# A change to a kernel

A Trainium2 kernel in raw Bass. Each change is traced through the code before it is run; then its result is given, and at the end why.

## The inputs

From the reference program:

~~~python
kernel_name = 'mk_metaformer_d2_conv_nhwc768_r4_6e9143'
~~~

The reference program's inputs, by name, type and shape:

~~~text
x: float32 [8, 16, 16, 192]
L0_conv_w_qkv: float32 [576, 192]
L0_conv_b_qkv: float32 [576]
L0_conv_w_proj: float32 [192, 192]
L0_conv_b_proj: float32 [192]
L0_ffn_Wg: float32 [32, 192]
L0_ffn_e_bias: float32 [32]
L0_ffn_W_gate_up: float32 [32, 192, 928]
L0_ffn_W_down: float32 [32, 464, 192]
L0_ffn_Wsg: float32 [192, 928]
L0_ffn_Wsu: float32 [192, 928]
L0_ffn_Wsd: float32 [928, 192]
L1_conv_Wq: float32 [192, 192]
L1_conv_bq: float32 [192]
L1_conv_Wk: float32 [192, 192]
L1_conv_bk: float32 [192]
L1_conv_Wv: float32 [192, 192]
L1_conv_bv: float32 [192]
L1_conv_Wo: float32 [192, 192]
L1_conv_bo: float32 [192]
L1_ffn_norm1_w: float32 [192]
L1_ffn_w_qkv: float32 [192, 288]
L1_ffn_w_out: float32 [192, 192]
L1_ffn_norm2_w: float32 [192]
L1_ffn_w_router: float32 [192, 16]
L1_ffn_w_gate_up: float32 [16, 192, 768]
L1_ffn_w_down: float32 [16, 384, 192]
~~~

## The kernel

This version passes the check below. Parts that the changes do not touch are left out, as marked.

~~~python
from contextlib import ExitStack
import numpy as np
import concourse.bass as bass
from concourse import mybir
P = 128
B, IMG, C = 8, 16, 192
NT = B * IMG * IMG // P
# ... lines 8 to 14 stand in the diff
DC0 = 4
DP0 = I0 // DC0
SC = IS0 // DP0
E1, FF, NKV = 16, 384, 3
REP = NH // NKV
DC1 = FF // P
NSORT = 2 * TOK // P + E1
KW0 = 11 * IMG
# ... lines 23 to 28 stand in the diff
U32 = mybir.dt.uint32
ALU = mybir.AluOpType
ACT = mybir.ActivationFunctionType
AX = mybir.AxisListType.X
CF = {}
CB = {}
def _lay(table, items):
    at = 0
# ... lines 37 to 40 left out
NCF = _lay(CF, [("ident", P), ("iota_slot", CAP), ("iota_tok", P), ("cos", 2 * HD), ("sin", 2 * HD),
                ("tiles", 16), ("sorted", NSORT), ("half", 2), ("neg", 6), ("back", 1)])
NCB = _lay(CB, [("identb", P), ("tri", P), ("ones", P), ("mask_n", 4 * KW0), ("mask_w", 512),
                ("mask_c0", 512), ("mask_c1", 512), ("tokinfo", 6)])
def constants():
# ... lines 46 to 48 left out
    def put(arr, table, name, val):
        at, n = table[name]
# ... lines 51 to 59 left out
    put(f, CF, "tiles", np.arange(16) * P)
# ... lines 61 to 104 left out
def build(nc, d, out):
    ctx = ExitStack()
    with ctx:
        def sb(name, shape, dt=F32):
            return ctx.enter_context(nc.sbuf_tensor(name, shape, dt))
        def sem(name):
            return ctx.enter_context(nc.semaphore(name))
        cf = sb("cf", [P, NCF])
        cb = sb("cb", [P, NCB], BF16)
        def cst(name):
            at, n = CF[name]
            return cf[:, at:at + n]
        def cstb(name, off=0, n=None):
            at, m = CB[name]
            return cb[:, at + off:at + off + (n if n is not None else m - off)]
        ident = cst("ident")
        x_all = sb("x_all", [P, NT, C])
        m_all = sb("m_all", [P, NT, C])
# ... lines 123 to 145 stand in the diff
                start = high[0]
            else:
                start = low[0]
# ... lines 149 to 166 stand in the diff
        probs = carve(3 * 512, True).rearrange("p (b k) -> p b k", b=3)
        probsT = carve(2 * 512, True).rearrange("p (b k) -> p b k", b=2)
        o_sb = carve(2 * C, True).rearrange("p (t c) -> p t c", t=2)
        row0 = carve(2 * (C + E0), True).rearrange("p (t c) -> p t c", t=2)
# ... lines 171 to 175 left out
        hT = hT_words[0:DP0, :].rearrange("p (c t) -> p c t", c=SC)
# ... lines 177 to 200 left out
        h_sb = h_words[:, :].rearrange("p (r f) -> p r f", r=2)
# ... lines 202 to 205 left out
        qk = hTs_words[:, 0:4 * NH * HD].rearrange("p (r e) -> p r e", e=HD)
        xs_words = sb("xs_words", [P, 2 * C])
        xs = xs_words[:, :].rearrange("p (r c) -> p r c", r=2)
# ... lines 209 to 215 stand in the diff
        counts = sb("counts", [P, 6, E1])
        cmp = sb("cmp", [P, E1, 16])
        cmp2 = sb("cmp2", [P, NSORT, E1])
# ... lines 219 to 221 left out
        tile_e = sb("tile_e", [P, NSORT])
        tile_ei = sb("tile_ei", [P, NSORT], I32)
        BK = [ctx.enter_context(nc.psum_tensor(f"bank{j}", [P, 512], F32)) for j in range(8)]
        S0, S1, T0, T1, O0, O1, M0, M1 = BK
        SCORE, PT, OB, COMB = [S0, S1, M0, M1], [T0, T1], [O0, O1], [T0, M1]
        GATE = [T0, T1, O0, O1, S0, S1]
        def gate_act(c):
            return probs[0:DP0, (c % 6) // 2, (c % 2) * 256:(c % 2) * 256 + 256]
        rows0 = nc.dram_tensor("rows0", [TOK, C + E0], F32)
        sorted_x = nc.dram_tensor("sorted_x", [NSORT * P, C], F32)
        sorted_y = nc.dram_tensor("sorted_y", [NSORT * P, C], F32)
        rows0_t = rows0[:, :].rearrange("(i t p) c -> i p t c", t=2, p=P)
        S = {}
        def s(name):
            if name not in S:
                S[name] = sem(name)
            return S[name]
# ... lines 239 to 243 left out
        def psem(name):
            return s(f"att_{name}")
# ... lines 246 to 251 left out
        def await_(eng, a, name, i, k):
            eng.wait_ge(psem(name), count(a, name, i, k))
# ... lines 254 to 294 left out
        def head_groups(a):
# ... lines 296 to 298 left out
            order = []
# ... lines 300 to 306 left out
        def split_qk(a, i, link):
            nq, nk = 2 * NH, 2 * qk_rows(a, 0)[2]
            f = qk[:, 0:nq + nk, :]
            def part(side, at, n=1, step=1):
                r0, rows = ((0, nq), (nq, nk), (0, nq + nk))[side]
# ... lines 312 to 314 left out
            def first():
# ... lines 316 to 334 left out
        def transpose_qk(pe, a, i):
            await_(pe, a, "parts", i, 1)
            for is_k, h0, heads, bank in head_groups(a):
                for h in range(heads):
                    for t in range(2):
                        q0, k0, _ = qk_rows(a, t)
# ... lines 341 to 344 left out
        def attention_pe(pe, a, i, routed=None, extra={}):
            def scores(u):
# ... lines 347 to 357 left out
                bank = SCORE[u % 4]
# ... lines 359 to 364 left out
            def transposes(u):
                t, heads, k0, kw, pieces, _ = a.groups[u]
# ... lines 367 to 378 left out
            def pv(u):
                t, heads, k0, kw, pieces, _ = a.groups[u]
# ... lines 381 to 395 left out
                ins.then_inc(psem("pv"), 1)
            for u in range(a.n + 3):
# ... lines 398 to 403 left out
                if u >= 3:
# ... lines 405 to 419 stand in the diff
            def copy_pt(u):
                _, heads, _, _, pieces, _ = a.groups[u]
# ... lines 422 to 427 left out
                ins.then_inc(psem("ptd"), 1)
            def normalise(t):
# ... lines 430 to 432 left out
                nc.vector.tensor_tensor(o_sb[:, t, :].rearrange("p (h e) -> p h e", e=HD), ov[:, :, 0:HD],
                                        rden[:, t, :].unsqueeze(2).to_broadcast([P, NH, HD]), ALU.mult)\
                    .then_inc(psem("norm"), 1)
            for u in range(a.n + 4):
                if u < a.n:
                    _, heads, _, kw, _, _ = a.groups[u]
                    await_(dve, a, "scores", i, u + 1)
                    g = len(heads)
                    nc.vector.tensor_reduce(neg_max[:, u % 4, 0:g],
                                            SCORE[u % 4][:, 0:g * kw].rearrange("p (g k) -> p g k", g=g),
                                            AX, ALU.max, negate=True).then_inc(psem("max"), 1)
# ... lines 444 to 450 left out
        def attention_act(act, a, i, before={}):
            for u in range(a.n + 2):
                if u in before:
                    before[u]()
                if u < a.n:
                    _, heads, _, kw, _, _ = a.groups[u]
# ... lines 457 to 463 left out
                    ins.then_inc(psem("exp"), 1)
                if u >= 2 and u % 2 == 1:
                    v = u - 2
                    _, heads, _, _, pieces, _ = a.groups[v]
# ... lines 468 to 471 left out
                    for c, (_, n, _) in enumerate(pieces):
                        ins = nc.scalar.activation(probsT[0:n, v % 2, c * w:(c + 1) * w], PT[v % 2][0:n, c * w:(c + 1) * w],
# ... lines 474 to 480 stand in the diff
                await_(act, a, "qkT", i, n + 1)
                nc.scalar.activation(qkT[:, h0:h0 + heads, :].rearrange("p h t -> p (h t)"),
                                     bank[:, :].bitcast(BF16)[:, 0:heads * 256], ACT.Copy,
                                     scale=float(HD) ** -0.5).then_inc(psem("qkTa"), 1)
            return [lambda n=n, g=g: step(n, *g[1:]) for n, g in enumerate(head_groups(a)) if not g[0]]
        def qk_copies_dve(dve, a, i):
            def step(n, h0, heads, bank):
                await_(dve, a, "qkT", i, n + 1)
# ... lines 489 to 519 stand in the diff
                await_(dve, a, "qkv", i, t + 1)
                nc.vector.tensor_tensor(qk.rearrange("p (s t h) e -> p s t (h e)", s=2, t=2)[:, :, t, :],
                                        bank[:, 0:2 * C].rearrange("p (s n) -> p s n", s=2),
                                        brow[:, 0:2 * C].rearrange("p (s n) -> p s n", s=2), ALU.add)\
                    .then_inc(psem("read"), 1)
            await_(dve, a, "qkv", i, 3)
# ... lines 526 to 531 left out
            ins.then_inc(psem("v"), 1)
        def turns(eng, n, body, first=0):
# ... lines 534 to 553 left out
        def ln_apply(dst, i):
            for t in range(2):
                ins = nc.vector.tensor_scalar(dst[:, t, 0:C], tile_x(i, t), mean_var[:, t, 0:1], rstd[:, t:t + 1],
                                              ALU.subtract, ALU.mult)
            return ins
# ... lines 559 to 573 stand in the diff
            sp.dma_start(x_all[:, 0:2, :], x_d[:, 0:2, :]).then_inc(s("x0_loaded"), 16)
            sp.dma_start(cf[:, :], d["cf"]).then_inc(s("cf_loaded"), 16)
            sp.dma_start(wqkv[:, :, :], chunked(d["L0_conv_w_qkv"])).then_inc(s("wqkv_loaded"), 16)
            sp.dma_start(brow[:, :], d["brow0"]).then_inc(s("wqkv_loaded"), 16)
# ... lines 578 to 592 stand in the diff
                             (norm_w, d["norm_w"]), (wr1, chunked(d["L1_ffn_w_router"]))):
                sp.dma_start(dst[:, :, :], src).then_inc(s("wf_loaded"), 16)
            sp.wait_ge(s("set"), 1)
# ... lines 596 to 598 left out
            with sp.Fori(0, B) as i:
                sp.wait_ge(s("a_row"), i + 1)
                sp.dma_start(rows0_t[bass.ds(i, 1), :, :, :].rearrange("a p t c -> (a p) t c"), row0)\
                    .then_inc(s("row_stored"), 16)
            sp.wait_ge(s("a_done"), B + 1)
            for dst, src in ((wqkv, chunked(d["L1_conv_w"])), (wproj, chunked(d["L1_conv_Wo"])), (brow, d["brow1"])):
                sp.dma_start(dst[:, :] if len(dst.shape) == 2 else dst[:, :, :], src).then_inc(s("wc_loaded"), 16)
# ... lines 606 to 618 stand in the diff
            sp.wait_ge(s("c_done"), B)
            sp.wait_ge(s("c_m"), B + 1)
            sp.dma_start(gu1_flat[:, EARLY:E1, :], gu1_d[:, EARLY:E1, :]).then_inc(s("ffn1_loaded"), 16)
            sp.dma_start(dn1_flat[:, :, :], dn1_d).then_inc(s("ffn1_loaded"), 16)
            with sp.Fori(0, NSORT // 2) as n:
                sp.wait_ge(s("f_yc"), n + 2)
# ... lines 625 to 627 left out
            for n in range(NT):
                sp.wait_ge(s("g_out"), n + 1)
                sp.dma_start(o[:, n, :], x_all[:, n, :]).then_inc(s("stored"), 16)
            sp.wait_ge(s("stored"), 16 * NT)
        @block.gpsimd
        def _(pool):
# ... lines 634 to 721 left out
        def _(act):
            def a_head(i, k):
                act.wait_ge(s("a_xT"), k)
                copy_pair(xnT).then_inc(s("a_xTc"), 1)
            a_head(0, 1)
            run(qk_copies_act(act, NEIGH, 0))
            def a_body(i, more):
# ... lines 729 to 731 left out
                act.wait_ge(s("a_tT"), i + 1)
                copy_pair(xnT).then_inc(s("a_tTc"), 1)
                act.wait_ge(s("a_logits"), i + 1)
                nc.scalar.activation(expl[:, :, :], two(M1[:, 0:2 * E0]), ACT.Exp, scale=-1.0).then_inc(s("a_expl"), 1)
                for c in range(SC):
                    act.wait_ge(s("a_gu"), SC * i + c + 1)
                    if c >= 6:
                        act.wait_ge(s("a_h"), SC * i + c - 5)
                    nc.scalar.activation(gate_act(c), GATE[c % 6][0:DP0, 0:256], ACT.Silu).then_inc(s("a_silu"), 1)
                if more:
                    run(qk_copies_act(act, NEIGH, i + 1))
# ... lines 743 to 749 stand in the diff
            b_rows(0)
            def b_body(jj, more):
                for r in range(2):
                    act.wait_ge(s(f"b_gu{r}"), 2 * jj + 1)
                    nc.scalar.activation(h_sb[:, r, :], (S0, O0)[r][:, 0:I0], ACT.Silu).then_inc(s(f"b_silu{r}"), 1)
                if more:
                    b_rows(jj + 1)
                act.wait_ge(s("b_hT0"), jj + 1)
                nc.scalar.activation(hTs[0:DP0, 0, :], PT[0][0:DP0, :], ACT.Copy).then_inc(s("b_hTc0"), 1)
            turns(act, NPAIR // 2, b_body)
            def c_copy(k):
                act.wait_ge(s("c_xT"), k)
                copy_pair(xnT).then_inc(s("c_xTc"), 1)
# ... lines 763 to 791 left out
                    router()
# ... lines 793 to 799 stand in the diff
                for r in range(2):
                    act.wait_ge(s(f"f_gu{r}"), 2 * n + 1)
                    nc.scalar.activation(h_sb[:, r, 0:FF], (S0, O0)[r][:, 0:FF], ACT.Silu)\
                        .then_inc(s(f"f_silu{r}"), 1)
                act.wait_ge(s("f_hT0"), n + 1)
                nc.scalar.activation(hTs[:, 0, 0:FF], PT[0][:, 0:FF], ACT.Copy).then_inc(s("f_hTc0"), 1)
# ... lines 806 to 809 left out
        def _(dve):
# ... lines 811 to 848 left out
            def a_body(i, more, first=False):
# ... lines 850 to 866 left out
                if first:
                    dve.wait_ge(s("router_loaded"), 16 * 2)
# ... lines 869 to 887 left out
                for t in range(2):
                    ins = nc.vector.tensor_scalar(row0[:, t, C:C + E0], expl[:, t, :], wsum[:, t, 1:2], 2.5,
                                                  ALU.mult, ALU.mult)
                ins.then_inc(s("a_row"), 1)
                for c in range(SC):
                    dve.wait_ge(s("a_silu"), SC * i + c + 1)
                    nc.vector.tensor_tensor(hT[:, c, :], gate_act(c), GATE[c % 6][0:DP0, 256:512], ALU.mult)\
                        .then_inc(s("a_h"), 1)
                if more:
                    run(qk_copies_dve(dve, NEIGH, i + 1))
                link(nc.vector.tensor_scalar(sig[:, :, :], mask[:, :, :], -4096.0, 4096.0, ALU.mult, ALU.add))
                dve.wait_ge(s("a_pos"), i + 1)
                link(nc.vector.tensor_tensor(pos[:, :, :], two(M1[:, 0:2 * E0]), sig[:, :, :], ALU.add))
# ... lines 901 to 926 left out
            def b_body(jj, more):
# ... lines 928 to 938 left out
                def part(k):
# ... lines 940 to 1084 left out
                                          cst("tiles").unsqueeze(1).to_broadcast([P, E1, 16]), ALU.is_gt))
# ... lines 1086 to 1110 left out
            def f_body(n, more):
# ... lines 1112 to 1120 left out
                nc.vector.tensor_copy(y_f[:, :, :], two(M1[:, 0:2 * C])).then_inc(s("f_yc"), 1)
            turns(dve, NSORT // 2, f_body)
            for n in range(NT):
                r = n % 2
                dve.wait_ge(s(f"g_got{r}"), 32 * (n // 2 + 1))
                nc.vector.scalar_tensor_tensor(x_all[:, n, :], xs[:, r, 0:C], w12_all[:, n, 0:1], x_all[:, n, :],
                                               ALU.mult, ALU.add).then_inc(s("g_link"), 1)
                dve.wait_ge(s("g_link"), n + 1)
                nc.vector.scalar_tensor_tensor(x_all[:, n, :], y_f[:, r, :], w12_all[:, n, 1:2], x_all[:, n, :],
                                               ALU.mult, ALU.add).then_inc(s("g_out"), 1)
# ... lines 1131 to 1133 left out
        def _(pe):
# ... lines 1135 to 1143 left out
            transpose_qk(pe, NEIGH, 0)
            attention_pe(pe, NEIGH, 0)
# ... lines 1146 to 1152 stand in the diff
                    a_head(i + 1)
                pe.wait_ge(s("a_tn"), i + 1)
                transpose_pair(pe, row0).then_inc(s("a_tT"), 1)
# ... lines 1156 to 1177 stand in the diff
                nc.tensor.matmul(M1[:, 0:E0], ones, before0[:, :], start=False, stop=True)
                nc.tensor.matmul(M1[:, E0:2 * E0], tri, mask_b[:, 1, :], start=True, stop=False)
                nc.tensor.matmul(M1[:, E0:2 * E0], ones, mask_b[:, 0, :], start=False, stop=False)
                nc.tensor.matmul(M1[:, E0:2 * E0], ones, before0[:, :], start=False, stop=True)\
                    .then_inc(s("a_pos"), 1)
                pe.wait_ge(s("a_h"), SC * i + SC)
                if more:
# ... lines 1185 to 1191 stand in the diff
                def rest():
                    shared_down(1).then_inc(s("a_shared"), 1)
# ... lines 1194 to 1206 left out
            pe.wait_ge(s("a_done"), B + 1)
# ... lines 1208 to 1230 stand in the diff
                if more:
                    b_rows(jj + 1)
                for r in range(2):
# ... lines 1234 to 1240 stand in the diff
                    pe.wait_ge(s(f"b_hTc{r}"), jj + 1)
                    pe.wait_ge(s(f"ring_dn{r}"), 16 * jj + 16)
                    for c in range(DC0):
# ... lines 1244 to 1250 stand in the diff
            turns(pe, NPAIR // 2, b_body)
            pe.wait_ge(s("b_done"), LINKS["B"] * (NPAIR // 2))
# ... lines 1253 to 1262 left out
            def c_norm(src, k):
                pe.wait_ge(*src)
                transpose_pair(pe, xn).then_inc(s("c_xT"), 1)
# ... lines 1266 to 1272 left out
            project(pe, WINDOW, wproj, 0)
            def c_body(i, more):
# ... lines 1275 to 1285 stand in the diff
                def next_qkv():
# ... lines 1287 to 1292 left out
                project(pe, CAUSAL, wof, i)
# ... lines 1294 to 1306 stand in the diff
                    project(pe, WINDOW, wproj, i + 1)
# ... lines 1308 to 1315 left out
            nc.tensor.matmul(T1[:, 0:E1], ones, before_all[:, NT, :], start=True, stop=True).then_inc(s("e_pos"), 1)
# ... lines 1317 to 1328 left out
            def f_gate_up(n, expert):
                pe.wait_ge(s("f_xTc"), n + 1)
# ... lines 1331 to 1337 stand in the diff
                        ins.then_inc(s(f"f_gu{r}"), 1)
            f_rows(0)
            f_gate_up(0, experts(0))
            def f_body(n, more):
# ... lines 1342 to 1353 left out
                for r in range(2):
                    pe.wait_ge(s(f"f_hTc{r}"), n + 1)
                    for c in range(DC1):
                        ins = nc.tensor.matmul(M1[:, r * C:(r + 1) * C], hTs[:, r, c * P:(c + 1) * P],
                                               dn1_all[:, bass.ds(expert[r], 1), c, :].rearrange("p a f -> p (a f)"),
                                               start=(c == 0), stop=(c == DC1 - 1))
                ins.then_inc(s("f_y"), 1)
# ... lines 1361 to 1372 stand in the diff
    from concourse.bass_utils import run_bass_kernel_spmd as _run
    a = {k: np.asarray(v) for k, v in inputs.items()}
    cf, cb = constants()
    def rows(*vs):
# ... lines 1377 to 1393 stand in the diff
    arrays, d = {}, {}
    for name, shape in SHAPES.items():
# ... lines 1396 to 1403 left out
~~~

## The check

Each version is built for the chip and then run in the instruction-level simulator with its race detector on. The run must end, and the outputs must be finite and agree with the reference within bounds. A version can fail by a data race, a semaphore race, a deadlock, NaN or inf, wrong values, a read of memory that it has not written, or a refusal by the build. The simulator fills memory that was never written with NaN and refuses most reads of bytes that still belong to an earlier tile.

## Change 1, to the kernel above

~~~diff
--- before.py
+++ after.py
@@ -8,7 +8,7 @@
 TOK = NT * P
 NH, HD = 12, 16
 WIN = 7
-KC, KP = 2, C // 2
+KC, KP, KH = 2, C // 2, C - P
 E0, I0, IS0, TOP0, CAP = 32, 464, 928, 6, 48
 SLOT = 64
 NPAIR = E0 // 2
@@ -23,6 +23,8 @@
 BIG = 3.0e38
 NEG = -1.0e30
 RING = 2
+GUW0 = 6 * I0
+DNW0 = 2 * DC0 * C
 F32 = mybir.dt.float32
 BF16 = mybir.dt.bfloat16
 I32 = mybir.dt.int32
@@ -123,23 +125,22 @@
         mask12_all = sb("mask12_all", [P, NT, 2, E1], BF16)
         before_all = sb("before_all", [P, NT + 1, E1], BF16)
         w12_all = sb("w12_all", [P, NT, 2])
-        wqkv = sb("wqkv", [KP, KC, 3 * C])
-        wproj = sb("wproj", [KP, KC, C])
+        wqkv = sb("wqkv", [P, KC, 3 * C])
+        wproj = sb("wproj", [P, KC, C])
         brow = sb("brow", [P, 4 * C])
-        wg0 = sb("wg0", [KP, KC, E0])
+        wg0 = sb("wg0", [P, KC, E0])
         ebias = sb("ebias", [P, E0])
-        wqkvf = sb("wqkvf", [KP, KC, (NH + 2 * NKV) * HD])
-        wof = sb("wof", [KP, KC, C])
+        wqkvf = sb("wqkvf", [P, KC, (NH + 2 * NKV) * HD])
+        wof = sb("wof", [P, KC, C])
         norm_w = sb("norm_w", [P, 2, C])
-        wr1 = sb("wr1", [KP, KC, E1])
-        GU0 = KC * 2 * I0
-        DN0 = DC0 * C
+        wr1 = sb("wr1", [P, KC, E1])
         GU1 = KC * 2 * FF
         DN1 = DC1 * C
-        R = sb("R", [P, E1 * (GU1 + DN1)])
+        RW = E1 * (GU1 + DN1)
+        R = sb("R", [P, RW])
         gu1_all = R[0:KP, 0:E1 * GU1].rearrange("p (e k f) -> p e k f", e=E1, k=KC)
         dn1_all = R[:, E1 * GU1:E1 * (GU1 + DN1)].rearrange("p (e c f) -> p e c f", e=E1, c=DC1)
-        low, high = [0], [E1 * (GU1 + DN1)]
+        low, high = [0], [RW]
         def carve(words, at_end):
             if at_end:
                 high[0] -= words
@@ -149,18 +150,19 @@
                 low[0] += words
             assert low[0] <= high[0], (low, high)
             return R[:, start:start + words]
-        ring_gu = [carve(2 * GU0, False)[0:KP, :].rearrange("p (h k f) -> p h k f", h=2, k=KC) for _ in range(RING)]
-        ring_dn = [carve(2 * DN0, False)[0:DP0, :].rearrange("p (h c f) -> p h c f", h=2, c=DC0) for _ in range(RING)]
+        ring_gu = [carve(GUW0, False) for _ in range(RING)]
+        ring_dn = [carve(DNW0, False) for _ in range(RING)]
         rows_at = low[0]
-        wsg = carve(KC * IS0, False)[0:KP, :].rearrange("p (k f) -> p k f", k=KC)
-        wsu = carve(KC * IS0, False)[0:KP, :].rearrange("p (k f) -> p k f", k=KC)
-        wsd = carve(SC * C, False)[0:DP0, :].rearrange("p (c f) -> p c f", c=SC)
+        wsgu = carve(3 * IS0, False).rearrange("p (s f) -> p s f", s=3)
+        wsd = carve(SC * C, False).rearrange("p (c f) -> p c f", c=SC)
+        def half(k):
+            return slice(k * KH, (k + 1) * KH)
         ROW = C + E0
         assert rows_at + NPAIR * ROW + 2 * NPAIR <= low[0]
         slot_rows = R[:, rows_at:rows_at + NPAIR * ROW].rearrange("p (j c) -> p j c", j=NPAIR)
         pair_w = R[:, rows_at + C:rows_at + C + NPAIR * (ROW + 2)].rearrange("p (j c) -> p j c", j=NPAIR)[:, :, 0:2]
         xn = carve(2 * C, True).rearrange("p (t c) -> p t c", t=2)
-        xnT = carve(KC * 2 * P, True)[0:KP, :].rearrange("p (k t) -> p k t", k=KC)
+        xnT = carve(KC * 2 * P, True).rearrange("p (k t) -> p k t", k=KC)
         qk_parts = carve(4 * NH * P // 2, True).bitcast(BF16).rearrange("p (r s e) -> p r s e", s=8, e=HD)
         qkT = carve(2 * NH * P, True).bitcast(BF16).rearrange("p (h t) -> p h t", h=2 * NH)
         v_sb = carve(3 * NH * (HD + 1), True).rearrange("p (v h e) -> p v h e", v=3, h=NH)
@@ -209,7 +211,7 @@
         rope_c = xs_words[:, 0:15 * HD].rearrange("p (h e) -> p h e", e=HD)
         rope_s = sb("rope_s", [P, 15, HD])[:, :, :]
         v_causal = sb("v_causal", [P, 2, NKV, HD + 1])
-        xsT = sb("xsT", [KP, 2, KC, P])
+        xsT = sb("xsT", [P, 2, KC, P])
         wslot = sb("wslot", [P, NPAIR, 2])
         wsl = sb("wsl", [P, NPAIR])
         y_f = sb("y_f", [P, 2, C])
@@ -405,15 +407,14 @@
                     pv(u - 3)
             for t in range(2):
                 await_(pe, a, "norm", i, t + 1)
-                for k in range(KC):
-                    ins = nc.tensor.transpose(M0[0:KP, k * 256 + t * P:k * 256 + (t + 1) * P],
-                                              o_sb[:, t, :].rearrange("p (f k) -> p k f", k=KC)[:, k, :], ident)
+                ins = transpose_rows(o_sb[:, t, :], t * P, 256 + t * P, False)
             ins.then_inc(psem("oT"), 1)
         def project(pe, a, w, i):
             await_(pe, a, "oTc", i, 1)
             for t in range(2):
                 for k in range(KC):
-                    ins = nc.tensor.matmul(M1[:, t * C:(t + 1) * C], xnT[:, k, t * P:(t + 1) * P], w[:, k, :],
+                    rows = rows_of(k, 0)
+                    ins = nc.tensor.matmul(M1[:, t * C:(t + 1) * C], xnT[rows, k, t * P:(t + 1) * P], w[rows, k, :],
                                            start=(k == 0), stop=(k == KC - 1))
             ins.then_inc(psem("proj"), 1)
         def attention_dve(dve, a, i, link, between={}):
@@ -474,7 +475,7 @@
                                                    ACT.Copy)
                     ins.then_inc(psem("pta"), 1)
             await_(act, a, "oT", i, 1)
-            nc.scalar.activation(xnT[:, :, :], M0[0:KP, :].rearrange("p (k t) -> p k t", k=KC), ACT.Copy)\
+            nc.scalar.activation(xnT[:, :, :], M0[:, :].rearrange("p (k t) -> p k t", k=KC), ACT.Copy)\
                 .then_inc(psem("oTc"), 1)
         def qk_copies_act(act, a, i):
             def step(n, h0, heads, bank):
@@ -489,31 +490,45 @@
                 nc.vector.tensor_copy(qkT[:, h0:h0 + heads, :].rearrange("p h t -> p (h t)"),
                                       bank[:, :].bitcast(BF16)[:, 0:heads * 256]).then_inc(psem("qkTd"), 1)
             return [lambda n=n, g=g: step(n, *g[1:]) for n, g in enumerate(head_groups(a)) if g[0]]
-        def transpose_pair(pe, src):
+        def transpose_rows(rows, first, second, both):
+            nc.tensor.transpose(M0[:, first:first + P], rows[:, 0:P], ident)
+            if not both:
+                return nc.tensor.transpose(M0[0:KH, second:second + P], rows[:, P:C], ident)
+            for k in range(2):
+                ins = nc.tensor.matmul(M0[half(k), second:second + P], rows[:, P:C], ident, start=True, stop=True)
+            return ins
+        def rows_of(k, t):
+            return slice(0, P) if k == 0 else half(t)
+        def transpose_pair(pe, src, both=True):
             for t in range(2):
-                for k in range(KC):
-                    ins = nc.tensor.transpose(M0[0:KP, k * 256 + t * P:k * 256 + (t + 1) * P],
-                                              src[:, t, 0:C].rearrange("p (f k) -> p k f", k=KC)[:, k, :], ident)
+                ins = transpose_rows(src[:, t, 0:C], t * P, 256 + t * P, both)
             return ins
         def copy_pair(dst):
-            return nc.scalar.activation(dst[:, :, :], M0[0:KP, :].rearrange("p (k t) -> p k t", k=KC), ACT.Copy)
+            return nc.scalar.activation(dst[:, :, :], M0[:, :].rearrange("p (k t) -> p k t", k=KC), ACT.Copy)
         def qk_banks(a):
             return enumerate((S0, S1) if a is NEIGH else (T1, M1))
         def conv_qkv_pe(pe, a, w, i):
-            for t, bank in qk_banks(a):
-                for k in range(KC):
-                    ins = nc.tensor.matmul(bank[:, 0:2 * C], xnT[:, k, t * P:(t + 1) * P], w[:, k, 0:2 * C],
+            for k in range(KC):
+                for t, bank in qk_banks(a):
+                    rows = rows_of(k, t)
+                    ins = nc.tensor.matmul(bank[:, 0:2 * C], xnT[rows, k, t * P:(t + 1) * P], w[rows, k, 0:2 * C],
                                            start=(k == 0), stop=(k == KC - 1))
-                ins.then_inc(psem("qkv"), 1)
-            for t in range(2):
-                for k in range(KC):
-                    ins = nc.tensor.matmul(OB[t][:, 0:C], xnT[:, k, t * P:(t + 1) * P], w[:, k, 2 * C:3 * C],
-                                           start=(k == 0), stop=(k == KC - 1))
+                    if k:
+                        ins.then_inc(psem("qkv"), 1)
+            def values(t, k):
+                rows = rows_of(k, t)
+                return nc.tensor.matmul(OB[t][:, 0:C], xnT[rows, k, t * P:(t + 1) * P], w[rows, k, 2 * C:3 * C],
+                                        start=(k == 0), stop=(k == KC - 1))
+            values(0, 0)
             if a is NEIGH:
                 n = KW0 - P
                 for k in range(KC):
-                    ins = nc.tensor.matmul(O0[0:n, C:2 * C], xnT[:, k, P - n:P], w[:, k, 2 * C:3 * C],
-                                           start=(k == 0), stop=(k == KC - 1))
+                    rows = rows_of(k, 0)
+                    nc.tensor.matmul(O0[0:n, C:2 * C], xnT[rows, k, P - n:P], w[rows, k, 2 * C:3 * C],
+                                     start=False, stop=False)
+            values(1, 0)
+            values(0, 1)
+            ins = values(1, 1)
             ins.then_inc(psem("qkv"), 1)
         def conv_qkv_dve(dve, a, brow, i):
             for t, bank in qk_banks(a):
@@ -559,15 +574,15 @@
         EARLY = high[0] // GU1
         gu1_d = d["L1_ffn_w_gate_up"].rearrange("e (p k) f -> p e (k f)", k=KC)
         dn1_d = d["L1_ffn_w_down"].rearrange("e (p c) f -> p e (c f)", c=DC1)
-        gu0_d = d["L0_ffn_W_gate_up"].rearrange("(j r h) (p k) f -> r j p h (k f)", r=2, h=2, k=KC)
-        dn0_d = d["L0_ffn_W_down"].rearrange("(j r h) (p c) f -> r j p h (c f)", r=2, h=2, c=DC0)
+        gu0_d = d["ffn0_gu"].rearrange("(j r) p w -> r j p w", r=2)
+        dn0_d = d["ffn0_dn"].rearrange("(j r) p w -> r j p w", r=2)
         gu1_flat = R[0:KP, 0:E1 * GU1].rearrange("p (e w) -> p e w", e=E1)
         dn1_flat = R[:, E1 * GU1:E1 * (GU1 + DN1)].rearrange("p (e w) -> p e w", e=E1)
         sx = sorted_x[:, :].rearrange("(n r p) c -> r n p c", r=2, p=P)
         sy = sorted_y[:, :].rearrange("(n r p) c -> n p r c", r=2, p=P)
         ZEROS = C // E1
         def chunked(w):
-            return w.rearrange("(p k) n -> p k n", k=KC)
+            return w.rearrange("p (k n) -> p k n", k=KC)
         @block.sync
         def _(sp):
             x_d = d["x"].rearrange("(n p) c -> p n c", p=P)
@@ -578,15 +593,14 @@
             sp.dma_start(y0_words[:, 0:NCB], d["cb"]).then_inc(s("cb_loaded"), 16)
             sp.dma_start(wproj[:, :, :], chunked(d["L0_conv_w_proj"])).then_inc(s("wproj_loaded"), 16)
             sp.dma_start(x_all[:, 2:4, :], x_d[:, 2:4, :]).then_inc(s("x1_loaded"), 16)
-            for dst, src in ((wg0, chunked(d["L0_ffn_Wg"])), (ebias, d["ebias"])):
-                sp.dma_start(dst[:, :] if len(dst.shape) == 2 else dst[:, :, :], src).then_inc(s("router_loaded"), 16)
-            for dst, src in ((wsg, chunked(d["L0_ffn_Wsg"])), (wsu, chunked(d["L0_ffn_Wsu"]))):
-                sp.dma_start(dst[:, :, :], src).then_inc(s("shared_loaded"), 16)
-            sp.dma_start(wsd[:, :, :], d["L0_ffn_Wsd"].rearrange("(c p) n -> p c n", p=DP0)).then_inc(s("wsd_loaded"), 16)
+            sp.dma_start(wg0[:, :, :], chunked(d["L0_ffn_Wg"])).then_inc(s("router_loaded"), 16)
+            sp.dma_start(ebias[:, :], d["ebias"]).then_inc(s("router_loaded"), 16)
+            sp.dma_start(wsgu[:, :, :], d["shared_gu"].rearrange("p (s f) -> p s f", s=3)).then_inc(s("shared_loaded"), 16)
+            sp.dma_start(wsd[:, :, :], d["shared_dn"].rearrange("p (c n) -> p c n", c=SC)).then_inc(s("wsd_loaded"), 16)
             sp.dma_start(x_all[:, 4:NT, :], x_d[:, 4:NT, :]).then_inc(s("x_loaded"), 16)
             def load_pair(jj, r):
-                sp.dma_start(ring_gu[r].rearrange("p h k f -> p h (k f)"), gu0_d[r][jj]).then_inc(s(f"ring_gu{r}"), 16)
-                sp.dma_start(ring_dn[r].rearrange("p h c f -> p h (c f)"), dn0_d[r][jj]).then_inc(s(f"ring_dn{r}"), 16)
+                sp.dma_start(ring_gu[r], gu0_d[r][jj]).then_inc(s(f"ring_gu{r}"), 16)
+                sp.dma_start(ring_dn[r], dn0_d[r][jj]).then_inc(s(f"ring_dn{r}"), 16)
             for r in range(2):
                 load_pair(0, r)
             for dst, src in ((wqkvf, chunked(d["L1_ffn_w_qkv"])), (wof, chunked(d["L1_ffn_w_out"])),
@@ -606,13 +620,11 @@
             with sp.Fori(1, NPAIR // 2) as jj:
                 for r in range(2):
                     sp.wait_ge(s(f"b_gu{r}"), 2 * jj)
-                    sp.dma_start(ring_gu[r].rearrange("p h k f -> p h (k f)"),
-                                 gu0_d[r][bass.ds(jj, 1)].rearrange("a p h w -> (a p) h w"))\
+                    sp.dma_start(ring_gu[r], gu0_d[r][bass.ds(jj, 1)].rearrange("a p w -> (a p) w"))\
                         .then_inc(s(f"ring_gu{r}"), 16)
                 sp.wait_ge(s("b_y"), jj)
                 for r in range(2):
-                    sp.dma_start(ring_dn[r].rearrange("p h c f -> p h (c f)"),
-                                 dn0_d[r][bass.ds(jj, 1)].rearrange("a p h w -> (a p) h w"))\
+                    sp.dma_start(ring_dn[r], dn0_d[r][bass.ds(jj, 1)].rearrange("a p w -> (a p) w"))\
                         .then_inc(s(f"ring_dn{r}"), 16)
             sp.wait_ge(s("b_y"), NPAIR // 2)
             sp.dma_start(gu1_flat[:, 0:EARLY, :], gu1_d[:, 0:EARLY, :]).then_inc(s("ffn1_loaded"), 16)
@@ -743,7 +755,7 @@
             turns(act, B, a_body)
             def b_rows(jj):
                 act.wait_ge(s("b_xT"), jj + 1)
-                nc.scalar.activation(xsT[:, :, :, :], M0[0:KP, :].rearrange("p (r k t) -> p r k t", r=2, k=KC),
+                nc.scalar.activation(xsT[:, :, :, :], M0[:, :].rearrange("p (r k t) -> p r k t", r=2, k=KC),
                                      ACT.Copy).then_inc(s("b_xTc"), 1)
             act.wait_ge(s("b_rows_first"), 16 * 2)
             nc.scalar.activation(xs[:, :, :], slot_rows[:, 0:2, 0:C], ACT.Copy).then_inc(s("b_x"), 1)
@@ -793,7 +805,7 @@
             turns(act, B, c_body)
             def f_rows(n):
                 act.wait_ge(s("f_xT"), n + 2)
-                nc.scalar.activation(xsT[:, :, :, :], M0[0:KP, :].rearrange("p (r k t) -> p r k t", r=2, k=KC),
+                nc.scalar.activation(xsT[0:KP, :, :, :], M0[0:KP, :].rearrange("p (r k t) -> p r k t", r=2, k=KC),
                                      ACT.Copy).then_inc(s("f_xTc"), 1)
             f_rows(0)
             def f_body(n, more):
@@ -1146,7 +1158,7 @@
             pe.wait_ge(s("wproj_loaded"), 16)
             project(pe, NEIGH, wproj, 0)
             pe.wait_ge(s("router_loaded"), 16 * 2)
-            pe.wait_ge(s("shared_loaded"), 16 * 2)
+            pe.wait_ge(s("shared_loaded"), 16)
             pe.wait_ge(s("wsd_loaded"), 16)
             def a_body(i, more):
                 if more:
@@ -1156,22 +1168,29 @@
                 pe.wait_ge(s("a_tTc"), i + 1)
                 for t in range(2):
                     for k in range(KC):
-                        ins = nc.tensor.matmul(M1[:, t * E0:(t + 1) * E0], xnT[:, k, t * P:(t + 1) * P], wg0[:, k, :],
-                                               start=(k == 0), stop=(k == KC - 1))
+                        rows = rows_of(k, 0)
+                        ins = nc.tensor.matmul(M1[:, t * E0:(t + 1) * E0], xnT[rows, k, t * P:(t + 1) * P],
+                                               wg0[rows, k, :], start=(k == 0), stop=(k == KC - 1))
                 ins.then_inc(s("a_logits"), 1)
-                for c in range(SC):
+                def gate_up(c, half_, k, stop=False):
+                    rows = rows_of(k, half_)
+                    return nc.tensor.matmul(GATE[c % 6][0:DP0, half_ * 256:(half_ + 1) * 256],
+                                            wsgu[rows, (2 if k else half_), c * DP0:(c + 1) * DP0], xnT[rows, k, :],
+                                            start=(k == 0 and half_ == 0), stop=stop)
+                for c in range(0, SC, 2):
                     if c == 2 and more:
                         await_(pe, NEIGH, "v", i + 1, 1)
                     if c == 4 and more:
                         await_(pe, NEIGH, "read", i + 1, 2)
-                    if c >= 6:
-                        pe.wait_ge(s("a_h"), SC * i + c - 5)
-                    for half, w in ((0, wsg), (1, wsu)):
-                        for k in range(KC):
-                            ins = nc.tensor.matmul(GATE[c % 6][0:DP0, half * 256:(half + 1) * 256],
-                                                   w[:, k, c * DP0:(c + 1) * DP0], xnT[:, k, :],
-                                                   start=(k == 0), stop=(k == KC - 1))
-                    ins.then_inc(s("a_gu"), 1)
+                    for d_ in range(2):
+                        if c + d_ >= 6:
+                            pe.wait_ge(s("a_h"), SC * i + c + d_ - 5)
+                        gate_up(c + d_, 0, 0)
+                        gate_up(c + d_, 1, 0)
+                    gate_up(c, 0, 1)
+                    gate_up(c + 1, 1, 1)
+                    gate_up(c, 1, 1, True).then_inc(s("a_gu"), 1)
+                    gate_up(c + 1, 0, 1, True).then_inc(s("a_gu"), 1)
                 pe.wait_ge(s("a_mask"), i + 1)
                 tri, ones = cstb("tri"), cstb("ones")
                 nc.tensor.matmul(M1[:, 0:E0], tri, mask_b[:, 0, :], start=True, stop=False)
@@ -1185,7 +1204,7 @@
                     transpose_qk(pe, NEIGH, i + 1)
                 def shared_down(t):
                     for c in range(SC):
-                        ins = nc.tensor.matmul(M0[:, t * C:(t + 1) * C], hT[:, c, t * P:(t + 1) * P], wsd[:, c, :],
+                        ins = nc.tensor.matmul(M0[:, t * C:(t + 1) * C], hT[:, c, t * P:(t + 1) * P], wsd[0:DP0, c, :],
                                                start=(c == 0), stop=(c == SC - 1))
                     return ins
                 shared_down(0)
@@ -1208,23 +1227,26 @@
             def b_rows(jj):
                 pe.wait_ge(s("b_x"), jj + 1)
                 for r in range(2):
-                    for k in range(KC):
-                        ins = nc.tensor.transpose(M0[0:KP, r * 256 + k * P:r * 256 + (k + 1) * P],
-                                                  xs[:, r, :].rearrange("p (f k) -> p k f", k=KC)[:, k, :], ident)
+                    ins = transpose_rows(xs[:, r, :], r * 256, r * 256 + P, True)
                 ins.then_inc(s("b_xT"), 1)
             def b_gate_up(jj):
                 for r in range(2):
                     pe.wait_ge(s(f"ring_gu{r}"), 16 * jj + 16)
                     if r == 0:
                         pe.wait_ge(s("b_xTc"), jj + 1)
-                    for part, bank in enumerate(((S0, S1), (O0, O1))[r]):
-                        for k in range(KC):
-                            for h in range(2):
-                                ins = nc.tensor.matmul(bank[h * SLOT:(h + 1) * SLOT, 0:I0],
-                                                       xsT[:, r, k, h * SLOT:(h + 1) * SLOT],
-                                                       ring_gu[r][:, h, k, part * I0:(part + 1) * I0],
-                                                       start=(k == 0), stop=(k == KC - 1))
-                        ins.then_inc(s(f"b_gu{r}"), 1)
+                    banks = ((S0, S1), (O0, O1))[r]
+                    for part, bank in enumerate(banks):
+                        for h in range(2):
+                            nc.tensor.matmul(bank[half(h), 0:I0], xsT[:, r, 0, half(h)],
+                                             ring_gu[r][:, (2 * h + part) * I0:(2 * h + part + 1) * I0],
+                                             start=True, stop=False)
+                    for h in range(2):
+                        for part, bank in enumerate(banks):
+                            ins = nc.tensor.matmul(bank[half(h), 0:I0], xsT[half(part), r, 1, half(h)],
+                                                   ring_gu[r][half(part), (4 + h) * I0:(5 + h) * I0],
+                                                   start=False, stop=True)
+                            if h:
+                                ins.then_inc(s(f"b_gu{r}"), 1)
             b_rows(0)
             b_gate_up(0)
             def b_body(jj, more):
@@ -1234,7 +1256,7 @@
                     pe.wait_ge(s(f"b_h{r}"), jj + 1)
                     for c in range(DC0):
                         ins = nc.tensor.transpose(PT[r][0:DP0, c * P:(c + 1) * P],
-                                                  h_sb[:, r, :].rearrange("p (f c) -> p c f", c=DC0)[:, c, :], ident)
+                                                  h_sb[:, r, c * DP0:(c + 1) * DP0], ident)
                     ins.then_inc(s(f"b_hT{r}"), 1)
                 pe.wait_ge(s("b_yc"), jj + 1)
                 for r in range(2):
@@ -1244,7 +1266,8 @@
                         for h in range(2):
                             ins = nc.tensor.matmul(M1[h * SLOT:(h + 1) * SLOT, r * C:(r + 1) * C],
                                                    hTs[0:DP0, r, c * P + h * SLOT:c * P + (h + 1) * SLOT],
-                                                   ring_dn[r][:, h, c, :], start=(c == 0), stop=(c == DC0 - 1))
+                                                   ring_dn[r][0:DP0, (h * DC0 + c) * C:(h * DC0 + c + 1) * C],
+                                                   start=(c == 0), stop=(c == DC0 - 1))
                 ins.then_inc(s("b_y"), 1)
                 if more:
                     b_gate_up(jj + 1)
@@ -1275,11 +1298,13 @@
                 if more:
                     c_comb(i + 1, 0)
                 c_norm((s("c_xn"), 2 * i + 2), 3 * i + 2)
-                for t, bank in ((0, S0), (1, S1)):
-                    for k in range(KC):
-                        ins = nc.tensor.matmul(bank[:, 0:18 * HD], xnT[:, k, t * P:(t + 1) * P], wqkvf[:, k, :],
+                for k in range(KC):
+                    for t, bank in ((0, S0), (1, S1)):
+                        rows = rows_of(k, t)
+                        ins = nc.tensor.matmul(bank[:, 0:18 * HD], xnT[rows, k, t * P:(t + 1) * P], wqkvf[rows, k, :],
                                                start=(k == 0), stop=(k == KC - 1))
-                    ins.then_inc(psem("qkv"), 1)
+                        if k:
+                            ins.then_inc(psem("qkv"), 1)
                 if more:
                     c_comb(i + 1, 1)
                 transpose_qk(pe, CAUSAL, i)
@@ -1294,13 +1319,14 @@
                 if more:
                     transpose_qk(pe, WINDOW, i + 1)
                 pe.wait_ge(s("c_mr"), i + 1)
-                transpose_pair(pe, row0).then_inc(s("c_xT"), 1)
+                transpose_pair(pe, row0, False).then_inc(s("c_xT"), 1)
                 def logits():
                     pe.wait_ge(s("c_xTc"), 3 * i + (4 if more else 3))
                     for t in range(2):
                         for k in range(KC):
-                            ins = nc.tensor.matmul(M1[:, t * E1:(t + 1) * E1], xnT[:, k, t * P:(t + 1) * P],
-                                                   wr1[:, k, :], start=(k == 0), stop=(k == KC - 1))
+                            rows = rows_of(k, 0)
+                            ins = nc.tensor.matmul(M1[:, t * E1:(t + 1) * E1], xnT[rows, k, t * P:(t + 1) * P],
+                                                   wr1[rows, k, :], start=(k == 0), stop=(k == KC - 1))
                     ins.then_inc(s("c_logits"), 1)
                 if more:
                     attention_pe(pe, WINDOW, i + 1, i + 1, {1: logits})
@@ -1331,7 +1357,7 @@
                 for r in range(2):
                     for part, bank in enumerate(((S0, S1), (O0, O1))[r]):
                         for k in range(KC):
-                            ins = nc.tensor.matmul(bank[:, 0:FF], xsT[:, r, k, :],
+                            ins = nc.tensor.matmul(bank[:, 0:FF], xsT[0:KP, r, k, :],
                                                    gu1_all[:, bass.ds(expert[r], 1), k, part * FF:(part + 1) * FF]
                                                    .rearrange("p a f -> p (a f)"),
                                                    start=(k == 0), stop=(k == KC - 1))
@@ -1361,12 +1387,21 @@
                 if more:
                     f_gate_up(n + 1, following)
             turns(pe, NSORT // 2, f_body)
-SHAPES = {"x": (TOK, C), "cf": (P, NCF), "cb": (P, NCB), "L0_conv_w_qkv": (C, 3 * C), "L0_conv_w_proj": (C, C),
-          "brow0": (P, 4 * C), "L0_ffn_Wg": (C, E0), "ebias": (P, E0), "L0_ffn_Wsg": (C, IS0), "L0_ffn_Wsu": (C, IS0),
-          "L0_ffn_Wsd": (IS0, C), "L0_ffn_W_gate_up": (E0, C, 2 * I0), "L0_ffn_W_down": (E0, I0, C),
-          "L1_conv_w": (C, 3 * C), "L1_conv_Wo": (C, C), "brow1": (P, 4 * C), "L1_ffn_w_qkv": (C, 18 * HD),
-          "L1_ffn_w_out": (C, C), "norm_w": (P, 2 * C), "L1_ffn_w_router": (C, E1),
+SHAPES = {"x": (TOK, C), "cf": (P, NCF), "cb": (P, NCB), "L0_conv_w_qkv": (P, 2 * 3 * C), "L0_conv_w_proj": (P, 2 * C),
+          "brow0": (P, 4 * C), "L0_ffn_Wg": (P, 2 * E0), "ebias": (P, E0), "shared_gu": (P, 3 * IS0),
+          "shared_dn": (P, SC * C), "ffn0_gu": (NPAIR, P, GUW0), "ffn0_dn": (NPAIR, P, DNW0),
+          "L1_conv_w": (P, 2 * 3 * C), "L1_conv_Wo": (P, 2 * C), "brow1": (P, 4 * C), "L1_ffn_w_qkv": (P, 2 * 18 * HD),
+          "L1_ffn_w_out": (P, 2 * C), "norm_w": (P, 2 * C), "L1_ffn_w_router": (P, 2 * E1),
           "L1_ffn_w_gate_up": (E1, C, 2 * FF), "L1_ffn_w_down": (E1, FF, C)}
+def split_rows(w):
+    return np.concatenate([w[:P], np.concatenate([w[P:], w[P:]], 0)], 1)
+def gate_and_up(g, u):
+    return np.concatenate([g[:P], u[:P], np.concatenate([g[P:], u[P:]], 0)], 1)
+def down_chunks(w, rows):
+    n = w.shape[0] // rows
+    out = np.zeros((P, n, w.shape[1]), np.float32)
+    out[:rows] = w.reshape(n, rows, w.shape[1]).transpose(1, 0, 2)
+    return out.reshape(P, -1)
 def kernel(**inputs):
     import concourse.bacc as _bacc
     from concourse import mybir as _mybir
@@ -1377,17 +1412,23 @@
         return np.ascontiguousarray(np.broadcast_to(np.concatenate(vs)[None], (P, sum(len(v) for v in vs))))
     even_odd = np.concatenate([np.arange(0, HD, 2), np.arange(1, HD, 2)])
     order = [h * HD + even_odd for h in range(NH + NKV)] + [np.arange((NH + NKV) * HD, (NH + 2 * NKV) * HD)]
+    gu, dn = a["L0_ffn_W_gate_up"], a["L0_ffn_W_down"]
+    ffn0_gu = np.stack([np.concatenate([gu[e][:P] for e in (2 * j, 2 * j + 1)]
+                                       + [np.concatenate([gu[e][P:, :I0], gu[e][P:, I0:]], 0)
+                                          for e in (2 * j, 2 * j + 1)], 1) for j in range(NPAIR)])
+    ffn0_dn = np.stack([np.concatenate([down_chunks(dn[2 * j + h], DP0) for h in range(2)], 1) for j in range(NPAIR)])
     data = {
         "x": a["x"].reshape(TOK, C), "cf": cf, "cb": cb,
-        "L0_conv_w_qkv": a["L0_conv_w_qkv"].T, "L0_conv_w_proj": a["L0_conv_w_proj"].T,
-        "brow0": rows(a["L0_conv_b_qkv"], a["L0_conv_b_proj"]), "L0_ffn_Wg": a["L0_ffn_Wg"].T,
-        "ebias": rows(a["L0_ffn_e_bias"]), "L0_ffn_Wsg": a["L0_ffn_Wsg"], "L0_ffn_Wsu": a["L0_ffn_Wsu"],
-        "L0_ffn_Wsd": a["L0_ffn_Wsd"], "L0_ffn_W_gate_up": a["L0_ffn_W_gate_up"], "L0_ffn_W_down": a["L0_ffn_W_down"],
-        "L1_conv_w": np.concatenate([a["L1_conv_Wq"], a["L1_conv_Wk"], a["L1_conv_Wv"]], 1),
-        "L1_conv_Wo": a["L1_conv_Wo"],
+        "L0_conv_w_qkv": split_rows(a["L0_conv_w_qkv"].T), "L0_conv_w_proj": split_rows(a["L0_conv_w_proj"].T),
+        "brow0": rows(a["L0_conv_b_qkv"], a["L0_conv_b_proj"]), "L0_ffn_Wg": split_rows(a["L0_ffn_Wg"].T),
+        "ebias": rows(a["L0_ffn_e_bias"]), "shared_gu": gate_and_up(a["L0_ffn_Wsg"], a["L0_ffn_Wsu"]),
+        "shared_dn": down_chunks(a["L0_ffn_Wsd"], DP0), "ffn0_gu": ffn0_gu, "ffn0_dn": ffn0_dn,
+        "L1_conv_w": split_rows(np.concatenate([a["L1_conv_Wq"], a["L1_conv_Wk"], a["L1_conv_Wv"]], 1)),
+        "L1_conv_Wo": split_rows(a["L1_conv_Wo"]),
         "brow1": rows(np.concatenate([a["L1_conv_bq"], a["L1_conv_bk"], a["L1_conv_bv"]]), a["L1_conv_bo"]),
-        "L1_ffn_w_qkv": a["L1_ffn_w_qkv"][:, np.concatenate(order)], "L1_ffn_w_out": a["L1_ffn_w_out"],
-        "norm_w": rows(a["L1_ffn_norm1_w"], a["L1_ffn_norm2_w"]), "L1_ffn_w_router": a["L1_ffn_w_router"],
+        "L1_ffn_w_qkv": split_rows(a["L1_ffn_w_qkv"][:, np.concatenate(order)]),
+        "L1_ffn_w_out": split_rows(a["L1_ffn_w_out"]),
+        "norm_w": rows(a["L1_ffn_norm1_w"], a["L1_ffn_norm2_w"]), "L1_ffn_w_router": split_rows(a["L1_ffn_w_router"]),
         "L1_ffn_w_gate_up": a["L1_ffn_w_gate_up"], "L1_ffn_w_down": a["L1_ffn_w_down"],
     }
     nc = _bacc.Bacc("TRN2", target_bir_lowering=False, num_devices=1)
~~~

### Trace

1. Hunks in order, without judgement.
- Constants: `KH = C - P` = 64, `GUW0 = 6*464` = 2784, `DNW0 = 2*4*192` = 1536.
- `wqkv`, `wproj`, `wg0`, `wqkvf`, `wof`, `wr1`, `xsT` grow from 96 to 128 partitions with unchanged words.
- `R` carve: `ring_gu` shrinks, `wsg`/`wsu` become `wsgu`, `xnT` covers 128 partitions.
- `attention_pe`, `project`: M0 transposes and M1 matmuls split C as 128 + 64.
- `transpose_rows`, `rows_of`, `transpose_pair`, `copy_pair`: new M0 layout.
- `conv_qkv_pe`: k outside t; value groups in O0/O1 interleave.
- SP: new DRAM layouts; `shared_loaded` gets one load.
- ACT: `b_rows` copies 128 partitions, `f_rows` keeps 96.
- PE: logits, `gate_up`, `shared_down`, `b_rows`, `b_gate_up`, the h transposes, down matmuls, CAUSAL qkv, router logits, `f_gate_up`.
- Host: `split_rows`, `gate_and_up`, `down_chunks`, `ffn0_*`.

2. Carve arithmetic. DP0 = 116, SC = 8, FF = 384, so RW = 16*(1536+576) = 33792. The low side is 2*(2784+1536) + 2784 + 1536 = 12960 words, down from 15744. The high side has the same words. The slot rows need 16*224+32 = 3616 from `rows_at`; 2784+1536 = 4320 are available, so the assert holds. The `pair_w` slice ends at 192+16*226 = 3808, inside too. Nothing grows per partition.

3. Who now lies under `slot_rows`? Formerly 3712 words of `wsg`/`wsu` covered it. Now relative words 2784..3583 fall in `wsd`, hit by pairs 12 to 15. Does a gather reach them before the last `shared_down(1)` has read `wsd`? The gather's waits are in the omitted pool lines and the slot-table matmuls in omitted PE lines. A gather needs the complete table from the last tile, whose positions come from `a_pos`, and PE issues `shared_down` shortly after. This stays open: the printed lines neither show a race nor exclude it.

4. Transposed layout. For tile t, `transpose_rows(..., t*P, 256+t*P, both)` puts channels 0..127 at columns t*128 on all partitions. Channels 128..191 go at 256+t*128 on partitions 0..63, and with `both` also on 64..127, by `rows[:, P:C]` (128 by 64) against `ident`: out [64,128]. The copy as `(k t)` gives xnT[k=0] with 128 channels and k=1 with two copies of 64. `split_rows` places w[:128], then w[128:] twice. Products match for either half.

5. Does the copy of all M0 after a one-half transpose read unwritten words? In `attention_pe` and the c-phase router, partitions 64..127 of columns 256..511 are not rewritten. The first M0 user, `a_head(0, 1)`, takes the full pair: both halves times two tiles fill every column of all 128 partitions. Later contents there are finite scores or sums. Consumers `project` and both logits use `rows_of(k, 0)`, hence only partitions 0..63. The stale half is never contracted.

6. Identity matmul versus transpose: a NaN in any `xs` row would spread through 0*NaN. An ACT copy already fed all 128 rows of `slot_rows` (pairs 0 and 1) to `xs`, and partitions 96..127 of that region held no weights before. How empty slots are filled is in omitted lines. Now weights cover all 128 partitions there, so stale words are finite rather than unwritten (`wsd` rows 116..127 are zeros from `down_chunks`). This makes NaN less likely than before.

7. `conv_qkv_pe`, for NEIGH. k=0 starts S0 and S1 with full rows; k=1 uses partitions 0..63 into S0 (inc 1) and 64..127 into S1 (inc 2). The final value matmul is inc 3, agreeing with DVE's `t + 1` and 3. Are the value groups in O0 damaged? `values(0, 0)` start clears O0's bits over all four quadrants and sets columns 0..191. The neighbour block (n = 48) at columns 192..383 has start=False: bits clear, so k=0 overwrites and sets, k=1 adds. `values(0, 1)` then adds to columns 0..191. There is no second start in O0. The missing stop on the neighbour block has no effect by the Trainium skill's PSUM page.

8. Row tiles into one bank: that page says two TensorE writes from different row tiles of one tiling mode into one bank × quadrant at the same time collide. In qkv the concurrent halves go to S0/S1 (T1/M1 for WINDOW) and O0/O1. CAUSAL is the same. `b_gate_up` ties part 0 to rows 0..63 and S0 or O0, part 1 to rows 64..127 and S1 or O1, for both h. No bank there mixes halves.

9. `gate_up`, c=0: full-row starts in T0 and T1, each second half start=False onto cleared bits. Then A: rows 0..63 to T0; B: rows 64..127 to T1; C: rows 64..127 to T0; D: rows 0..63 to T1. Can A overlap C in T0? C uses B's row group, which streams 256 columns first, and B is issued after A; matmuls start and complete in program order by the Trainium skill's TensorE page. C therefore follows B's stream, when A's is also over; D follows C. The separation rests on the array, with no semaphore, so a drain overlap is the residual risk. The alternating order keeps directly adjacent halves in different banks.

10. Its semaphores. Trips are c = 0, 2, 4, 6, waits at 2 and 4 kept. At c=6 the waits are `a_h` ≥ 8i+1 (T0) and ≥ 8i+2 (T1); both come from chunks 0 and 1, whose `a_gu` increments are long issued. Last trip i=7: 57 and 58 out of 56+8. There are eight `a_gu` per i, C marking chunk c after A, D marking c+1 after B. ACT's read of T0 after C is beside D in T1, another bank. No cycle.

11. Weights: `wsgu` plane 0 gate, 1 up, 2 holds gate tail on partitions 0..63 and up tail on 64..127; `half(half_)` selects properly. `ffn0_gu` columns: expert h at (2h+part)*464, tails at (4+h)*464, six planes = 2784. The last slice ends at 6*464.

12. `b_gu{r}`: increments only at h=1, two per jj. The first says S0 (or O0) has both h halves; ACT waits 2jj+1. SP waits 2jj before reloading the ring, met only after the last read of pair jj-1. S1 being written earlier is safe: PE waited `b_h{r}` in `b_body` before `b_gate_up(jj + 1)`.

13. Down path: `h_sb[:, r, c*DP0:(c+1)*DP0]` puts f = c*116+p on partition p; `down_chunks` stores w[c*116+p] likewise. Indices (h*4+c)*192 end at 1536. `wsd[0:DP0]` matches the old `(c p)` order.

14. Loads: `router_loaded` is still 32, `shared_loaded` 16 for one DMA, and PE waits 16. Whether an omitted line waits for 32 is not visible. The f phase keeps the interleaved 96-row layout on `xsT[0:KP]` and `gu1_all`, consistently. CAUSAL qkv increments remain two.

15. Weighing: numbers, counts and layouts agree. The riskiest new accesses are the gate tails in shared banks, closed by the A, B, C, D order with distinct adjacent banks, and slot rows over `wsd`, whose guard is not printed. No printed line produces a failure; the forecast is a pass, with a data race as the main alternative.

Verdict before the run: it passes the check (chance of passing: 75 in 100).

### Result

The version failed with a data race.

~~~text
PsumBankConflict: PSUM bank conflict (core 0): PE WRITE(bank2) and the earlier PE WRITE(bank2) both use PSUM bank 2, partitions 0-31, and nothing orders them: the earlier instruction is PE instruction #235 and engine PE is only synchronized with PE instructions through #226. PSUM collision: two Tensor Engine matmuls from different row tiles (stationary operands at SBUF partitions 0 and 64, tiling mode 64x128) write the same PSUM bank quadrant (partitions 0-115 and 0-115) without ordering. The PE array runs different row tiles of one tiling mode concurrently; on trn2 this is NRT error 1004 (PSUM_COLLISION) at 4 or more fp32 columns per matmul and silently wrong sums at 1-2 columns.
Prior Instruction I-3441 :  PE Matmult out=[dt.float32@bank2_set:[[512, 116], [1, 256]]] in=[dt.float32@R_set+33152:[[33792, 64], [1, 256]], dt.float32@R_set+10496:[[33792, 64], [1, 116]]] start_tensor_calc=False stop_tensor_calc=False tile_size=(64, 128) tile_position=(0, 0) 
Current Instruction I-3443 :  PE Matmult out=[dt.float32@bank2_set+256:[[512, 116], [1, 256]]] in=[dt.float32@R_set+2195840:[[33792, 64], [1, 256]], dt.float32@R_set+2173184:[[33792, 64], [1, 116]]] start_tensor_calc=False stop_tensor_calc=True tile_size=(64, 128) tile_position=(64, 0)  update:S[a_gu]++1
~~~

## Trying a fix

The message's bank2 is T0. Instruction I-3441 is `gate_up(c, 0, 1)`: stationary rows 0 to 63, columns from 0. I-3443 is `gate_up(c, 1, 1, True)`: rows 64 to 127, columns from 256, and it carries `a_gu`. Between them comes only `gate_up(c + 1, 1, 1)`, another row tile 64 matmul, in T1. Queue order is not ordering for two row tiles of mode 64x128, so step 9's excuse fails. The lines at fault are the tail calls, together with the bank choice `GATE[c % 6]` for both halves. This repair separates the row tiles by bank: per pair of chunks, gates in the even bank and ups in the odd one. Swapping the calls cannot do this, since each bank still needs both tails. The concurrent halves in qkv and `b_gate_up` already keep the row tiles in separate banks.

~~~diff
--- before.py
+++ after.py
@@ -228,4 +228,6 @@
         SCORE, PT, OB, COMB = [S0, S1, M0, M1], [T0, T1], [O0, O1], [T0, M1]
         GATE = [T0, T1, O0, O1, S0, S1]
+        def gate_psum(c, side):
+            return GATE[c // 2 * 2 % 6 + side][0:DP0, (c % 2) * 256:(c % 2) * 256 + 256]
         def gate_act(c):
             return probs[0:DP0, (c % 6) // 2, (c % 2) * 256:(c % 2) * 256 + 256]
@@ -747,8 +749,8 @@
                 nc.scalar.activation(expl[:, :, :], two(M1[:, 0:2 * E0]), ACT.Exp, scale=-1.0).then_inc(s("a_expl"), 1)
                 for c in range(SC):
-                    act.wait_ge(s("a_gu"), SC * i + c + 1)
+                    act.wait_ge(s("a_gu"), SC * i + c // 2 * 2 + 2)
                     if c >= 6:
                         act.wait_ge(s("a_h"), SC * i + c - 5)
-                    nc.scalar.activation(gate_act(c), GATE[c % 6][0:DP0, 0:256], ACT.Silu).then_inc(s("a_silu"), 1)
+                    nc.scalar.activation(gate_act(c), gate_psum(c, 0), ACT.Silu).then_inc(s("a_silu"), 1)
                 if more:
                     run(qk_copies_act(act, NEIGH, i + 1))
@@ -904,5 +906,5 @@
                 for c in range(SC):
                     dve.wait_ge(s("a_silu"), SC * i + c + 1)
-                    nc.vector.tensor_tensor(hT[:, c, :], gate_act(c), GATE[c % 6][0:DP0, 256:512], ALU.mult)\
+                    nc.vector.tensor_tensor(hT[:, c, :], gate_act(c), gate_psum(c, 1), ALU.mult)\
                         .then_inc(s("a_h"), 1)
                 if more:
@@ -1175,7 +1177,7 @@
                 def gate_up(c, half_, k, stop=False):
                     rows = rows_of(k, half_)
-                    return nc.tensor.matmul(GATE[c % 6][0:DP0, half_ * 256:(half_ + 1) * 256],
+                    return nc.tensor.matmul(gate_psum(c, half_),
                                             wsgu[rows, (2 if k else half_), c * DP0:(c + 1) * DP0], xnT[rows, k, :],
-                                            start=(k == 0 and half_ == 0), stop=stop)
+                                            start=(k == 0 and c % 2 == 0), stop=stop)
                 for c in range(0, SC, 2):
                     if c == 2 and more:
@@ -1183,13 +1185,13 @@
                     if c == 4 and more:
                         await_(pe, NEIGH, "read", i + 1, 2)
+                    if c >= 6:
+                        pe.wait_ge(s("a_h"), SC * i + c - 4)
                     for d_ in range(2):
-                        if c + d_ >= 6:
-                            pe.wait_ge(s("a_h"), SC * i + c + d_ - 5)
                         gate_up(c + d_, 0, 0)
                         gate_up(c + d_, 1, 0)
                     gate_up(c, 0, 1)
-                    gate_up(c + 1, 1, 1)
-                    gate_up(c, 1, 1, True).then_inc(s("a_gu"), 1)
+                    gate_up(c, 1, 1)
                     gate_up(c + 1, 0, 1, True).then_inc(s("a_gu"), 1)
+                    gate_up(c + 1, 1, 1, True).then_inc(s("a_gu"), 1)
                 pe.wait_ge(s("a_mask"), i + 1)
                 tri, ones = cstb("tri"), cstb("ones")
~~~

Each gate bank now receives tails of one row tile only. Because a pair shares both banks, ACT waits for both `a_gu` increments and PE waits for `a_h` of both old chunks before rewriting T0 and T1; the totals stay eight per turn. Only the first chunk's full-row matmul starts a bank, so its neighbour's columns are overwritten and kept. What remains is a later fault that this early stop hid, such as the slot rows over `wsd`, so a pass is likely but not sure. Chance of passing: 77 in 100.

The patched version passed the check.

The run confirms that giving each row tile its own bank removes the conflict and that the pairwise counts of `a_gu` and `a_h` hold in the simulator; the patched version was not run on a chip. The patch cures the fault. In exchange, ACT starts on an even chunk only after all four tails of its pair, and PE waits for `a_h` of chunks 0 and 1 before touching T0 at c = 6.

## Why change 1 failed

The deciding rule is the one that step 8 cites from the PSUM page: different row tiles of one tiling mode may run concurrently, and software must keep them from writing one bank and quadrant at the same time. Disjoint columns do not help.

Before the change both k steps contracted 96 rows from partition 0. They were therefore one row tile, for which queue order is enough.

That page reports measured error 1004 for such writes at 4 or more fp32 columns; here there are 256. Harm on a chip is therefore likely, although no run of this version on a chip is shown.

The trace in hindsight. Step 9 went wrong. It found the pair A and C in T0, then closed it with "C therefore follows B's stream, when A's is also over", while conceding "a drain overlap is the residual risk". Program order of matmul starts and completions was taken as separation of their PSUM writes, although step 8 had just stated the row-tile rule.

The same reading shows B and D in T1, rows 64-127 then 0-63, a pair that the message does not name. "D follows C" is likewise only program order, and it does not separate D's writes to T1 from B's. The patched version parts this pair too.

Step 15 then took the A, B, C, D order "with distinct adjacent banks" as closing the point, though adjacency is not the rule. Its "No printed line produces a failure" is false for the same reason. Step 8's check of the other places holds: in qkv and `b_gate_up` each half keeps its own bank.

Step 3's open question about slot rows over `wsd` applies equally to the patched version, whose carve is unchanged. In the passing run the race detector reported nothing there, but the lines that would show the guard are left out.

To carry over. When a contraction is split into 64-row halves run at SBUF partitions 0 and 64, list the bank and quadrants each half writes; give the two halves separate banks, as the patch does, or synchronize them where they meet in one bank and quadrant. Neither disjoint columns, queue order nor one matmul of the same tiling mode between them supplies that.
